# A change to a kernel

A Trainium2 kernel in raw Bass. Each change is traced through the code before it is run; then its result is given, and at the end why.

## The inputs

From the reference program:

~~~python
kernel_name = 'mk_cond_resid_d4_seqx_r8_5b4a4c'
~~~

The reference program's inputs, by name, type and shape:

~~~text
x: float32 [8, 128, 512]
itok_B_0_15: int32 [8]
itok_B_0_7: int32 [8]
itok_B_0_4: int32 [8]
itok_B_2_6: int32 [8]
L0_cond_weight: float32 [16, 512, 512]
L1_cond_W: float32 [512, 512]
L1_cond_Wr: float32 [8, 512]
L1_cond_A: float32 [8, 16, 512]
L1_cond_B: float32 [8, 512, 16]
L2_cond_weight: float32 [512, 512]
L2_cond_bias: float32 [512]
L2_cond_lora_A: float32 [5, 512, 32]
L2_cond_lora_B: float32 [512, 32]
L3_cond_W_gate: float32 [1376, 512]
L3_cond_W_up: float32 [1376, 512]
L3_cond_W_down: float32 [512, 1376]
L3_cond_A_gate: float32 [1, 16, 16, 512]
L3_cond_B_gate: float32 [1, 16, 1376, 16]
L3_cond_A_up: float32 [1, 16, 16, 512]
L3_cond_B_up: float32 [1, 16, 1376, 16]
L3_cond_A_down: float32 [1, 16, 16, 1376]
L3_cond_B_down: float32 [1, 16, 512, 16]
~~~

## The kernel

This version passes the check below. Parts that the changes do not touch are left out, as marked.

~~~python
from contextlib import ExitStack
import concourse.bass as bass
from concourse import mybir
F32 = mybir.dt.float32
F32R = mybir.dt.float32r
I32 = mybir.dt.int32
U32 = mybir.dt.uint32
ALU = mybir.AluOpType
ACT = mybir.ActivationFunctionType
AX_X = mybir.AxisListType.X
P = 128
B, S, D = 8, 128, 512
C = D // P
T = B * S
H = 2
HB = B // H
HT = T // H
E, R = 8, 16
ER = E * R
TM1 = ER + E
R2 = 32
RG = 2 * R
FC = 11
LANG_BIAS = 5.0
SCALING1 = 2.0
SCALING = 0.5
BANK = 512
RAWC = C - 1
KC = C - 1
W0_RING = 3
WD_RING = 4
def bass_four_residual_layers(nc, xT, ids0, ids1, ids2, ids3, w0, w1, aw1, b1, w2, a2, b2, bias2,
                              wgu, agu, sel, bgu, wd, ad, bd, out):
    ctx = ExitStack()
    with ctx:
        base = (nc.sbuf_base + 31) // 32 * 32
        def at(name, off, shape, dt=F32):
            return nc.alloc_sbuf_tensor_at(name, [P, *shape], dt, offset=base + off)
        KB = 1024
        o_xf, o_xb, o_act = 0, 16 * KB, 48 * KB
# ... lines 41 to 44 left out
        o_wgu = 136 * KB
        o_raw = o_wgu + 16 * KB
        o_slot2 = o_raw + 16 * KB
        o_bst = o_slot2 + 8 * KB
# ... lines 49 to 51 left out
        x_f = at("x_f", o_xf, [C, T])
# ... lines 53 to 71 left out
        b2_raw = at("b2_raw", o_bst + 5 * KB, [D])
        b2_hl = at("b2_hl", o_slot2, [2, D], F32R)
        t2_st = at("t2_st", o_w0 + 12 * KB, [T], F32R)
        agu_raw = at("agu_raw", o_w0 + 8 * KB, [B, C, RG])
        agu_hl = at("agu_hl", o_w0, [B, C, 2, RG], F32R)
        t3_uv = at("t3_uv", o_w0 + 16 * KB, [T], F32R)
        t3_st = at("t3_st", o_tp, [2, T], F32R)
        bgu_raw = [at(f"bgu_raw{i}", o_raw + i * 4 * KB, [B // 2, 2, P]) for i in range(2)]
        wgu_raw = [at(f"wgu_raw{i}", o_raw + (8 + i * 4) * KB, [C, 2, P]) for i in range(2)]
        bgu_st = [at(f"bgu_st{i}", o_bst + i * 4 * KB, [B // 2, 2, P], F32R) for i in range(2)]
        wgu_hl = [at(f"wgu_hl{i}", o_wgu + i * 8 * KB, [2, C, 2, P], F32R) for i in range(2)]
        act_hl = at("act_hl", o_act, [FC, 2, T], F32R)
        ad_raw = at("ad_raw", o_act + 80 * KB, [B, FC, R])
        ad_hl = at("ad_hl", o_ad, [B, FC, 2, R], F32R)
        wd_lo_places = [o_slot2, o_slot2 + 4 * KB] + [o_xb + i * 4 * KB for i in range(8)] + [o_bst]
        wd_hl = [at(f"wd_hl{f}", wd_lo_places[f], [2, D], F32R) for f in range(FC)]
        bd_raw = at("bd_raw", o_raw, [B // 2, D])
        bd_st = at("bd_st", o_wgu, [B // 2, D], F32R)
        y_out = [at(f"y_out{i}", o_wgu + (8 + 2 * i) * KB, [D]) for i in range(2)]
        m = [o_misc]
        def own(name, shape, dt=F32):
            n = 4
            for k in shape:
                n *= k
            t = at(name, m[0], shape, dt)
            m[0] += (n + 31) // 32 * 32
            return t
        ident = own("ident", [P])
        wd_raw = [own(f"wd_raw{i}", [D]) for i in range(WD_RING)]
        act_f = [own(f"act_f{i}", [HT]) for i in range(2)]
        td_parts = [own(f"td_parts{i}", [P]) for i in range(2)]
        td_st = [own(f"td_st{i}", [P], F32R) for i in range(2)]
        td_f = [own(f"td_f{i}", [R]) for i in range(2)]
        sel_raw = own("sel_raw", [2 * P + 1])
        sel_r = own("sel_r", [2, P], F32R)
        bias_sb = own("bias_sb", [C])
        lo_rows16 = own("lo_rows16", [1])
        lang_i = own("lang_i", [B], I32)
# ... lines 110 to 121 left out
        bank = [ctx.enter_context(nc.psum_tensor(f"bank{i}", [P, BANK], F32)) for i in range(8)]
        def sem(name):
            return ctx.enter_context(nc.semaphore(name))
# ... lines 125 to 131 left out
        wgu_in = [sem(f"wgu_in{i}") for i in range(2)]
        bgu_in = [sem(f"bgu_in{i}") for i in range(2)]
        ad_in, bd_in = sem("ad_in"), sem("bd_in")
        wd_in = [sem(f"wd_in{i}") for i in range(WD_RING)]
        out_sent = [sem(f"out_sent{i}") for i in range(2)]
        const_step, ident_ready, masks_ready, iota_ready = (sem(n) for n in (
            "const_step", "ident_ready", "masks_ready", "iota_ready"))
        t3_zeroed, td_zeroed = sem("t3_zeroed"), sem("td_zeroed")
# ... lines 140 to 142 left out
        l2_tm, l3_tm, t3_done = sem("l2_tm"), sem("l3_tm"), sem("t3_done")
        main_done = sem("main_done")
        gate_done, up_done = sem("gate_done"), sem("up_done")
        td_done, td_tr, down_done = sem("td_done"), sem("td_tr"), sem("down_done")
        w0_hi, y0_copied, x1_hi = sem("w0_hi"), sem("y0_copied"), sem("x1_hi")
        w12_hi, gap_exp, hg_hi = sem("w12_hi"), sem("gap_exp"), sem("hg_hi")
        x_hi, t2_hi, t3_uv_hi, t3_hi = sem("x_hi"), sem("t2_hi"), sem("t3_uv_hi"), sem("t3_hi")
        sel_copied = sem("sel_copied")
        wgu_hi, bgu_hi, silu_done, act_hi = sem("wgu_hi"), sem("bgu_hi"), sem("silu_done"), sem("act_hi")
        ad_hi, wd_hi, bd_hi = sem("ad_hi"), sem("wd_hi"), sem("bd_hi")
        td_copied, out_copied = sem("td_copied"), sem("out_copied")
        w0_lo, x1_sum, x1_lo = sem("w0_lo"), sem("x1_sum"), sem("x1_lo")
        w12_lo, router_step, gap_ready, h_gated_ready = (sem(n) for n in (
            "w12_lo", "router_step", "gap_ready", "h_gated_ready"))
        hg_lo, x_sum, x_lo = sem("hg_lo"), sem("x_sum"), sem("x_lo")
        t2_lo, t3_uv_lo, t3_lo = sem("t2_lo"), sem("t3_uv_lo"), sem("t3_lo")
        wgu_lo, bgu_ready, act_mul, act_lo = sem("wgu_lo"), sem("bgu_ready"), sem("act_mul"), sem("act_lo")
        ad_lo, wd_lo, bd_ready = sem("ad_lo"), sem("wd_lo"), sem("bd_ready")
        td_sum, td_hi, td_ready = sem("td_sum"), sem("td_hi"), sem("td_ready")
        def w0_landed(b):
            return 16 * (b // W0_RING + (b % W0_RING > 0))
        def number(l, h, o):
            return 8 * (l - 1) + C * h + o
# ... lines 166 to 186 left out
        T3_BLOCKS = [(g, par) for g in range(2) for par in range(2)]
        def t3_block(h, g, par):
            rows = slice(64 * par, 64 * par + 64)
            dst = t3_st[rows, g, h * HT:(h + 1) * HT].rearrange("p (q b s) -> p q b s", b=2, s=S)
            src = bank[2 + g][rows].rearrange("p (q b s) -> p q b s", b=2, s=S)
            return dst[:, :, par], src[:, :, par]
        block = ctx.enter_context(nc.Block())
        @block.sync
        def _(sp):
            def id_of(src, b, last):
                return sp.value_load(src[0:1, b:b + 1], min_val=0, max_val=last)
            sp.dma_start(x_f[:, :, 0:S], xT[0]).then_inc(x_in[0], 16)
            adapter = id_of(ids0, 0, w0.shape[0] - 1)
            for c in range(C):
                sp.dma_start(w0_raw[0][:, c], w0[adapter][:, c * D:(c + 1) * D]).then_inc(w0c_in[c], 16)
            for b in range(1, B):
                sp.dma_start(x_f[:, :, b * S:(b + 1) * S], xT[b]).then_inc(x_in[b], 16)
                adapter = id_of(ids0, b, w0.shape[0] - 1)
                if b == W0_RING:
# ... lines 206 to 228 left out
            for b in range(B):
                sp.dma_start(agu_raw[:, b], agu[adapter3[b]]).then_inc(agu_in, 16)
            def load_gate_up(fc, slot):
                sp.dma_start(wgu_raw[slot][:], wgu[fc]).then_inc(wgu_in[slot], 16)
                for b in range(B):
                    rows = slice(64 * (b % 2), 64 * (b % 2) + 64)
                    sp.dma_start(bgu_raw[slot][rows, b // 2], bgu[adapter3[b], fc]).then_inc(bgu_in[slot], 16)
            sp.wait_ge(w12_lo, nth["w2_3"])
            load_gate_up(0, 0)
            load_gate_up(1, 1)
            with sp.Fori(0, 4) as i:
                for u in range(2):
                    fc = 2 * i + 2 + u
                    sp.wait_ge(wgu_lo, 2 * i + 1 + u)
                    sp.wait_ge(bgu_ready, 2 * i + 1 + u)
                    load_gate_up(fc, u)
            sp.wait_ge(wgu_lo, FC - 2)
            sp.wait_ge(bgu_ready, FC - 2)
            load_gate_up(FC - 1, 0)
            for b in range(B):
                sp.dma_start(ad_raw[:, b], ad[adapter3[b]]).then_inc(ad_in, 16)
            for f in range(FC):
                if f >= WD_RING:
                    sp.wait_ge(wd_lo, f - WD_RING + 1)
                sp.dma_start(wd_raw[f % WD_RING][:], wd[:, f]).then_inc(wd_in[f % WD_RING], 16)
                if f == WD_RING:
                    sp.wait_ge(bgu_ready, FC)
                    sp.wait_ge(wgu_lo, FC)
                    for b in range(B):
                        rows = slice(64 * (b % 2), 64 * (b % 2) + 64)
                        sp.dma_start(bd_raw[rows, b // 2], bd[adapter3[b]]).then_inc(bd_in, 16)
            for b in range(B):
                sp.wait_ge(out_copied, b + 1)
                sp.dma_start(out[b], y_out[b % 2][:]).then_inc(out_sent[b % 2], 16)
            for i in range(2):
                sp.wait_ge(out_sent[i], 16 * B // 2)
        @block.gpsimd
        def _(pool):
            pool.memset(ident[:], 0.0).then_inc(const_step, 1)
            pool.wait_ge(const_step, 1)
            pool.affine_select(out=ident[:], in_=ident[:], compare_op=ALU.not_equal, fill=1.0, base=0,
                               pattern=[[-1, P]], channel_multiplier=1).then_inc(ident_ready, 1)
            pool.iota(iota_e[:], [[1, E]], base=0, channel_multiplier=0,
                      allow_small_or_imprecise_dtypes=True).then_inc(iota_ready, 1)
            pool.memset(td_parts[0][:], 0.0)
            pool.memset(td_parts[1][:], 0.0).then_inc(td_zeroed, 1)
            for b in range(1, B):
                cols = slice(b * S, (b + 1) * S)
                pool.wait_ge(x_in[b], 16)
                pool.tensor_copy(xa[:, 0, 0:KC, cols], x_f[:, 0:KC, cols]).then_inc(x0_hi, 1)
                pool.wait_ge(x0_hi, b)
                pool.tensor_tensor(xa[:, 1, 0:KC, cols], x_f[:, 0:KC, cols],
                                   xa[:, 0, 0:KC, cols].bitcast(F32), ALU.subtract).then_inc(x0_lo, 1)
            pool.wait_ge(l0_tr, B)
            pool.wait_ge(w12_lo, nth["a2"])
            pool.memset(t3_st[:].bitcast(F32), 0.0).then_inc(t3_zeroed, 1)
        @block.scalar
        def _(act):
            def high(dst, src):
                return act.activation(dst, src, ACT.Copy)
            def split_hi(name):
                s, n = split_source[name]
                act.wait_ge(s, n)
                raw, hi, _ = split_views(name)
                high(hi, raw).then_inc(w12_hi, 1)
            def copy_y0(b):
                act.wait_ge(l0_tm, b + 1)
                if b >= 2:
                    act.wait_ge(l0_tr, b - 1)
                act.activation(y0[b % 2][:], bank[b % 2][:], ACT.Copy).then_inc(y0_copied, 1)
            def x1_high(b):
                cols = slice(b * S, (b + 1) * S)
                act.wait_ge(x1_sum, b + 1)
                high(xb[:, 0, :, cols], x_f[:, :, cols]).then_inc(x1_hi, 1)
            for b in range(1, B):
                act.wait_ge(w0_in[b % W0_RING], w0_landed(b))
                if b > W0_RING:
                    act.wait_ge(l0_tm, b - W0_RING + 1)
                high(w0_hl[b % W0_RING][:, 0], w0_raw[b % W0_RING][:, 0:KC]).then_inc(w0_hi, 1)
                if b >= 2:
                    copy_y0(b - 2)
# ... lines 310 to 323 left out
            def router_exp(h):
                act.wait_ge(gap_ready, h + 1)
                act.activation(gap_e[:], gap[:], ACT.Exp).then_inc(gap_exp, 1)
            def hg_high(h):
                act.wait_ge(l1_tr, h + 1)
                high(hg_hl[:, 0, h * HT:(h + 1) * HT], bank[0][:]).then_inc(hg_hi, 1)
            def x_high(l, h, o):
                n = number(l, h, o)
                dst = (xa if l == 1 else xb)[:, 0, o, h * HT:(h + 1) * HT]
                act.wait_ge(x_sum, n + 1)
                high(dst, x_f[:, o, h * HT:(h + 1) * HT]).then_inc(x_hi, 1)
# ... lines 335 to 346 left out
            def t2_high(h):
                act.wait_ge(l2_tm, h + 1)
                act.activation(t2_st[0:2 * R2, h * HT:(h + 1) * HT], bank[h][0:2 * R2], ACT.Copy,
                               scale=SCALING).then_inc(t2_hi, 1)
            def gate_up_hi(fc, slot, uses, free):
                act.wait_ge(wgu_in[slot], 16 * uses)
                if free is not None:
                    act.wait_ge(up_done, free)
                high(wgu_hl[slot][:, 0], wgu_raw[slot][:]).then_inc(wgu_hi, 1)
                act.wait_ge(bgu_in[slot], 16 * B * uses)
                high(bgu_st[slot][:], bgu_raw[slot][:]).then_inc(bgu_hi, 1)
            t2_high(0)
            split_hi("agu")
            act.wait_ge(sel_in, 16)
            high(sel_r[:], sel_raw[:, 0:2 * P].rearrange("p (g m) -> p g m", g=2)).then_inc(sel_copied, 1)
            for o in range(C):
                x_high(2, 0, o)
# ... lines 364 to 368 left out
            def t3_uv_high(h):
                act.wait_ge(l3_tm, h + 1)
                high(t3_uv[0:2 * RG, h * HT:(h + 1) * HT], bank[h][0:2 * RG]).then_inc(t3_uv_hi, 1)
            def t3_high(h):
                act.wait_ge(t3_done, h + 1)
                act.wait_ge(t3_zeroed, 1)
                for g, par in T3_BLOCKS:
                    dst, src = t3_block(h, g, par)
                    high(dst, src).then_inc(t3_hi, 1)
            def silu_and_high(fc, h):
                n = 2 * fc + h
                act.wait_ge(gate_done, n + 1)
                act.activation(act_f[h][:], bank[4 + 2 * h][:], ACT.Silu).then_inc(silu_done, 1)
                act.wait_ge(act_mul, n + 1)
                high(act_hl[:, fc, 0, h * HT:(h + 1) * HT], act_f[h][:]).then_inc(act_hi, 1)
            def down_hi(f):
                act.wait_ge(wd_in[f % WD_RING], 16 * (f // WD_RING + 1))
                high(wd_hl[f][:, 0], wd_raw[f % WD_RING][:]).then_inc(wd_hi, 1)
            t3_uv_high(0)
            t3_high(0)
            t3_uv_high(1)
# ... lines 390 to 392 left out
            with act.Fori(0, 4) as i:
                for u in range(2):
                    fc = 2 * i + 1 + u
                    gate_up_hi(fc + 1, u, i + 2 if u == 0 else i + 2, 4 * i + 2 + 2 * u)
                    for h in range(H):
                        if h == 0:
                            act.wait_ge(act_lo, 2 * fc - 1)
                        else:
                            act.wait_ge(act_lo, 2 * fc)
                        silu_and_high(fc, h)
            act.wait_ge(ad_in, 16 * B)
            high(ad_hl[:, :, :, 0], ad_raw[:]).then_inc(ad_hi, 1)
            gate_up_hi(FC - 1, 0, 6, 2 * (FC - 2))
            for fc in (FC - 2, FC - 1):
                down_hi(fc - (FC - 2))
                for h in range(H):
                    act.wait_ge(act_lo, 2 * fc - 1 + h)
                    silu_and_high(fc, h)
            act.wait_ge(up_done, 2 * FC)
            for f in range(2, FC):
                down_hi(f)
            act.wait_ge(bd_in, 16 * B)
            high(bd_st[:], bd_raw[:]).then_inc(bd_hi, 1)
            def td_copy(b):
                act.wait_ge(td_tr, b + 1)
                act.activation(td_st[b % 2][:], bank[2 + b % 2][:, 0:S], ACT.Copy,
                               scale=SCALING).then_inc(td_copied, 1)
            def out_copy(b):
                act.wait_ge(down_done, b + 1)
                if b >= 2:
                    act.wait_ge(out_sent[b % 2], 16 * (b // 2))
                act.activation(y_out[b % 2][:], bank[4 + b % 4][:], ACT.Copy).then_inc(out_copied, 1)
            for b in range(B):
                td_copy(b)
                if b < B - 1:
                    out_copy(b)
            out_copy(B - 1)
        @block.vector
        def _(dve):
            def low(dst, src, hi):
                return dve.tensor_tensor(dst, src, hi.bitcast(F32), ALU.subtract)
            def split_lo(name):
                raw, hi, lo = split_views(name)
                dve.wait_ge(w12_hi, nth[name])
                low(lo, raw, hi).then_inc(w12_lo, 1)
            def x1_add(b):
                cols = slice(b * S, (b + 1) * S)
                dve.wait_ge(l0_tr, b + 1)
                dve.tensor_tensor(x_f[:, :, cols], bank[2 + b % 2][:].rearrange("p (c t) -> p c t", c=C),
                                  x_f[:, :, cols], ALU.add).then_inc(x1_sum, 1)
            def x1_low(b):
                cols = slice(b * S, (b + 1) * S)
                dve.wait_ge(x1_hi, b + 1)
                low(xb[:, 1, :, cols], x_f[:, :, cols], xb[:, 0, :, cols]).then_inc(x1_lo, 1)
            for q in range(4):
                last = dve.memset(lo_rows16[32 * q:32 * q + 32], -1.0 * (q % 2))
            last.then_inc(masks_ready, 1)
            for b in range(1, B):
                dve.wait_ge(w0_hi, b)
# ... lines 452 to 460 left out
            def step(ins):
                steps[0] += 1
                ins.then_inc(router_step, 1)
                dve.wait_ge(router_step, steps[0])
# ... lines 465 to 514 left out
            def hg_low(h):
                cols = slice(h * HT, (h + 1) * HT)
                dve.wait_ge(hg_hi, h + 1)
                low(hg_hl[:, 1, cols], bank[0][:], hg_hl[:, 0, cols]).then_inc(hg_lo, 1)
# ... lines 519 to 528 left out
            def x_low(l, h, o):
                cols = slice(h * HT, (h + 1) * HT)
                xs = xa if l == 1 else xb
                dve.wait_ge(x_hi, number(l, h, o) + 1)
                low(xs[:, 1, o, cols], x_f[:, o, cols], xs[:, 0, o, cols]).then_inc(x_lo, 1)
# ... lines 534 to 560 left out
            def gate_up_lo(fc, slot, n):
                dve.wait_ge(wgu_hi, n)
                low(wgu_hl[slot][:, 1], wgu_raw[slot][:], wgu_hl[slot][:, 0]).then_inc(wgu_lo, 1)
                dve.wait_ge(bgu_hi, n)
                dve.scalar_tensor_tensor(out=bgu_st[slot][:], in0=bgu_st[slot][:].bitcast(F32),
                                         scalar=lo_rows16[:, 0:1], in1=bgu_raw[slot][:],
                                         op0=ALU.mult, op1=ALU.add).then_inc(bgu_ready, 1)
# ... lines 568 to 574 left out
            def t3_uv_low(h):
                cols = slice(h * HT, (h + 1) * HT)
                dve.wait_ge(t3_uv_hi, h + 1)
                low(t3_uv[2 * RG:4 * RG, cols], bank[h][0:2 * RG], t3_uv[0:2 * RG, cols]).then_inc(t3_uv_lo, 1)
            def t3_low(h):
                if h == 0:
                    dve.wait_ge(sel_in, 16)
                for i, (g, par) in enumerate(T3_BLOCKS):
                    dst, src = t3_block(h, g, par)
                    dve.wait_ge(t3_hi, 4 * h + i + 1)
                    dve.scalar_tensor_tensor(out=dst, in0=dst.bitcast(F32),
                                             scalar=sel_raw[64 * par:64 * par + 64, 2 * P:2 * P + 1],
                                             in1=src, op0=ALU.mult, op1=ALU.add).then_inc(t3_lo, 1)
            def mul_and_low(fc, h):
                n = 2 * fc + h
                cols = slice(h * HT, (h + 1) * HT)
                dve.wait_ge(silu_done, n + 1)
                dve.wait_ge(up_done, n + 1)
                dve.tensor_tensor(act_f[h][:], bank[5 + 2 * h][:], act_f[h][:], ALU.mult).then_inc(act_mul, 1)
                dve.wait_ge(act_hi, n + 1)
                low(act_hl[:, fc, 1, cols], act_f[h][:], act_hl[:, fc, 0, cols]).then_inc(act_lo, 1)
            def down_lo(f):
                dve.wait_ge(wd_hi, f + 1)
                low(wd_hl[f][:, 1], wd_raw[f % WD_RING][:], wd_hl[f][:, 0]).then_inc(wd_lo, 1)
            t3_uv_low(0)
            t3_low(0)
            t3_uv_low(1)
# ... lines 602 to 604 left out
            with dve.Fori(0, 4) as i:
                for u in range(2):
                    fc = 2 * i + 1 + u
                    gate_up_lo(fc + 1, u, fc + 2)
                    for h in range(H):
                        mul_and_low(fc, h)
            dve.wait_ge(ad_hi, 1)
            low(ad_hl[:, :, :, 1], ad_raw[:], ad_hl[:, :, :, 0]).then_inc(ad_lo, 1)
            gate_up_lo(FC - 1, 0, FC)
            for fc in (FC - 2, FC - 1):
                down_lo(fc - (FC - 2))
                for h in range(H):
                    mul_and_low(fc, h)
            for f in range(2, FC):
                down_lo(f)
            dve.wait_ge(bd_hi, 1)
            dve.scalar_tensor_tensor(out=bd_st[:], in0=bd_st[:].bitcast(F32), scalar=lo_rows16[:, 0:1],
                                     in1=bd_raw[:], op0=ALU.mult, op1=ALU.add).then_inc(bd_ready, 1)
            dve.wait_ge(td_zeroed, 1)
            for b in range(B):
                dve.wait_ge(td_done, b + 1)
                cols = bank[b % 2][:, 0:2 * R].rearrange("p (k r) -> p r k", k=2)
                dve.tensor_reduce(td_f[b % 2][:], cols, AX_X, ALU.add).then_inc(td_sum, 1)
                part = td_parts[b % 2][:, 64 * (b % 2):64 * (b % 2) + 64]
                part = part.rearrange("p (d k r) -> p d k r", d=2, k=2)
                t = td_f[b % 2][:].unsqueeze(1).to_broadcast([P, 2, R])
                dve.wait_ge(td_sum, b + 1)
                if b >= 2:
                    dve.wait_ge(td_tr, b - 1)
                dve.tensor_copy(part[:, :, 0].bitcast(F32R), t).then_inc(td_hi, 1)
                dve.wait_ge(td_hi, b + 1)
                low(part[:, :, 1], t, part[:, :, 0]).then_inc(td_ready, 1)
        @block.tensor
        def _(pe):
            def transposes(dst, srcs):
                for k, src in enumerate(srcs):
                    ins = pe.transpose(dst[:, k * P:(k + 1) * P], src, ident[:])
                return ins
            def transpose_y0(b):
                pe.wait_ge(y0_copied, b + 1)
                if b >= 2:
                    pe.wait_ge(x1_sum, b - 1)
                transposes(bank[2 + b % 2], [y0[b % 2][:, c * P:(c + 1) * P] for c in range(C)]).then_inc(l0_tr, 1)
            for b in range(B):
# ... lines 649 to 657 left out
                else:
                    pe.wait_ge(w0_in[b % W0_RING], w0_landed(b))
                    pe.matmul(bank[b % 2][:], x_f[:, RAWC, cols], raw[:, RAWC], start=True,
                              stop=False).then_inc(w0_raw_used, 1)
                    pe.wait_ge(x0_lo, b)
                    pe.wait_ge(w0_lo, b)
# ... lines 664 to 693 left out
            def split_product(dst, w_hi, w_lo, x, h, start, stop):
                cols = slice(h * HT, (h + 1) * HT)
                pe.matmul(dst, w_hi, x[0][:, cols], start=start, stop=False)
                pe.matmul(dst, w_hi, x[1][:, cols], start=False, stop=False)
                return pe.matmul(dst, w_lo, x[0][:, cols], start=False, stop=stop)
# ... lines 699 to 707 left out
            def lora1(h, o):
                n = number(1, h, o)
                cols = slice(o * P, (o + 1) * P)
                split_product(bank[4 + n % 4][:], b1_hl[:, 0, cols], b1_hl[:, 1, cols],
                              (hg_hl[:, 0], hg_hl[:, 1]), h, False, True).then_inc(main_done, 1)
# ... lines 713 to 735 left out
            def delta2(h, o):
                for k in range(2):
                    ins = pe.matmul(bank[4 + number(2, h, o) % 4][:], b2_hl[:, k, o * P:(o + 1) * P],
                                    t2_st[:, h * HT:(h + 1) * HT], start=False, stop=(k == 1))
                ins.then_inc(main_done, 1)
# ... lines 741 to 753 left out
            def thin3(h):
                pe.wait_ge(x_lo, number(2, h, C - 1) + 1)
                thin(h, agu_hl, xb).then_inc(l3_tm, 1)
# ... lines 757 to 764 left out
            def gate_up_main(g, h, slot):
                for c in range(C):
                    hl = wgu_hl[slot]
                    split_product(bank[4 + 2 * h + g][:], hl[:, 0, c, g], hl[:, 1, c, g],
                                  (xb[:, 0, c], xb[:, 1, c]), h, c == 0, False)
            def gate_up_lora(g, h, slot):
                for q in range(2):
                    pair = 2 * h + q
                    ins = pe.matmul(bank[4 + 2 * h + g][:, q * 2 * S:(q + 1) * 2 * S], bgu_st[slot][:, pair, g],
                                    t3_st[:, g, pair * 2 * S:(pair + 1) * 2 * S], start=False, stop=(q == 1))
                ins.then_inc(up_done if g else gate_done, 1)
# ... lines 776 to 782 left out
            thin3(1)
            pe.wait_ge(bgu_ready, 1)
            pe.wait_ge(t3_lo, 4)
            for g in range(2):
# ... lines 787 to 793 left out
            with pe.Fori(0, (FC - 1) // 2) as i:
                for u in range(2):
                    fc = 2 * i + 1 + u
                    slot = 1 - u
                    pe.wait_ge(wgu_lo, fc + 1)
                    pe.wait_ge(bgu_ready, fc + 1)
                    for h in range(H):
                        pe.wait_ge(silu_done, 2 * fc - 1 + h)
                        gate_up_main(0, h, slot)
                        gate_up_lora(0, h, slot)
                        pe.wait_ge(act_mul, 2 * fc - 1 + h)
                        gate_up_main(1, h, slot)
                        gate_up_lora(1, h, slot)
            def act_tile(b, f, k):
                return act_hl[:, f, k, b * S:(b + 1) * S]
            def rank_product(b, f, k):
                return pe.matmul(bank[b % 2][:, 0:2 * R], act_tile(b, f, k), ad_hl[:, b, f],
                                 start=(f == 0 and k == 0), stop=(f == FC - 1 and k == 1))
            def transpose_td(b):
                pe.wait_ge(td_ready, b + 1)
                if b >= 2:
                    pe.wait_ge(td_copied, b - 1)
                transposes(bank[2 + b % 2], [td_parts[b % 2][:]]).then_inc(td_tr, 1)
            def finish(b):
                if b == 0:
                    pe.wait_ge(bd_ready, 1)
                pe.wait_ge(td_copied, b + 1)
                pe.matmul(bank[4 + b % 4][:], td_st[b % 2][:], bd_st[:, b // 2], start=False,
                          stop=True).then_inc(down_done, 1)
            pe.wait_ge(ad_lo, 1)
            for b in range(B):
                dst = bank[4 + b % 4][:]
                last = b == B - 1
                pe.wait_ge(act_lo, 2 * FC - 1 + (b >= HB))
                pe.wait_ge(act_mul, 2 * FC)
                if b >= 4:
                    pe.wait_ge(out_copied, b - 3)
                for c in range(C):
                    pe.matmul(dst[:, c * P:(c + 1) * P], x_f[:, c, b * S:(b + 1) * S], ident[:],
                              start=(c == 0), stop=False, is_transpose=True)
                if b >= 2:
                    pe.wait_ge(td_sum, b - 1)
                if last:
                    for f in range(FC):
                        for k in range(2):
                            ins = rank_product(b, f, k)
                    ins.then_inc(td_done, 1)
                for f in range(FC):
                    if b == 0:
                        pe.wait_ge(wd_lo, f + 1)
                    pe.matmul(dst, act_tile(b, f, 0), wd_hl[f][:, 0], start=False, stop=False)
                    pe.matmul(dst, act_tile(b, f, 0), wd_hl[f][:, 1], start=False, stop=False)
                    if not last:
                        rank_product(b, f, 0)
                    pe.matmul(dst, act_tile(b, f, 1), wd_hl[f][:, 0], start=False, stop=False)
                    if not last:
                        ins = rank_product(b, f, 1)
                    if b >= 1 and f == 3:
                        transpose_td(b - 1)
                    if b >= 1 and f == 6:
                        finish(b - 1)
                    if last and f == 8:
                        transpose_td(b)
                if not last:
                    ins.then_inc(td_done, 1)
            finish(B - 1)
def kernel(**inputs):
    import numpy as np
    import concourse.bacc as bacc
    from concourse import mybir as mb
    from concourse.bass_utils import run_bass_kernel_spmd as run
    a = {k: np.asarray(v) for k, v in inputs.items()}
    def chunked(w):
        *lead, k, n = w.shape
        return np.moveaxis(w.reshape(*lead, k // P, P, n), -3, -2)
    def padded(w, axis):
        shape = list(w.shape)
        shape[axis] = FC * P
        z = np.zeros(shape, w.dtype)
        z[tuple(slice(0, n) for n in w.shape)] = w
        return z
    def stacked(w, copies):
        *lead, r, n = w.shape
        return np.broadcast_to(w[..., None, :, :], (*lead, copies, r, n)).reshape(*lead, copies * r, n)
    def rank_sums():
        row, col = np.arange(P), np.arange(2 * P)
        same = ((row[:, None] // R % 2) == (col // P)) & ((row[:, None] % R) == (col % R))
        part = -(row // R % 2)[:, None]
        return np.concatenate([same * SCALING, part], axis=1).astype(np.float32)
    t = lambda w: np.swapaxes(w, -1, -2)
    w_sq = lambda w: chunked(t(w)).reshape(P, C, C, P).transpose(0, 2, 1, 3)
    gu = lambda g, u: np.stack([g, u], axis=-2)
    bg, bu = (padded(t(a[f"L3_cond_B_{n}"][0]), 2).reshape(16, R, FC, P) for n in ("gate", "up"))
    wg, wu = (chunked(padded(t(a[f"L3_cond_W_{n}"]), 1)).reshape(P, C, FC, P) for n in ("gate", "up"))
    arrays = {
        "xT": chunked(t(a["x"])),
        "ids0": a["itok_B_0_15"][None], "ids1": a["itok_B_0_7"], "ids2": a["itok_B_0_4"][None],
        "ids3": a["itok_B_2_6"][None],
        "w0": chunked(t(a["L0_cond_weight"])).reshape(16, P, C * D),
        "w1": w_sq(a["L1_cond_W"]),
        "aw1": chunked(np.concatenate([t(a["L1_cond_A"].reshape(ER, D)), t(a["L1_cond_Wr"])], axis=1)),
        "b1": np.swapaxes(a["L1_cond_B"], 1, 2).reshape(ER, D),
        "w2": w_sq(a["L2_cond_weight"]),
        "a2": chunked(a["L2_cond_lora_A"]),
        "b2": stacked(t(a["L2_cond_lora_B"]), 4),
        "bias2": a["L2_cond_bias"].reshape(C, P).T,
        "wgu": gu(wg, wu).transpose(2, 0, 1, 3, 4),
        "agu": chunked(np.concatenate([t(a["L3_cond_A_gate"][0]), t(a["L3_cond_A_up"][0])], axis=2)),
        "sel": rank_sums(),
        "bgu": stacked(gu(bg, bu).transpose(0, 2, 1, 3, 4).reshape(16, FC, R, 2 * P), 4),
        "wd": chunked(padded(t(a["L3_cond_W_down"]), 0)),
        "ad": chunked(padded(t(a["L3_cond_A_down"][0]), 1)),
        "bd": stacked(t(a["L3_cond_B_down"][0]), 4),
    }
    nc = bacc.Bacc("TRN2", target_bir_lowering=False, num_devices=1, dynamic_dma_scratch_size=1024)
    feed, args = {}, []
    for name, v in arrays.items():
        v = np.ascontiguousarray(v)
        feed[f"in_{name}"] = v
        args.append(nc.dram_tensor(f"in_{name}", v.shape, mb.dt.from_np(v.dtype), kind="ExternalInput").ap())
    out = nc.dram_tensor("out_0", (B, S, D), mb.dt.float32, kind="ExternalOutput").ap()
    bass_four_residual_layers(nc, *args, out)
    return run(nc, [feed], core_ids=[0]).results[0]["out_0"]
~~~

## The check

Each version is built for the chip and then run in the instruction-level simulator with its race detector on. The run must end, and the outputs must be finite and agree with the reference within bounds. A version can fail by a data race, a semaphore race, a deadlock, NaN or inf, wrong values, a read of memory that it has not written, or a refusal by the build. The simulator fills memory that was never written with NaN and refuses most reads of bytes that still belong to an earlier tile.

## Change 1, to the kernel above

~~~diff
--- before.py
+++ after.py
@@ -28,7 +28,6 @@
 RAWC = C - 1
 KC = C - 1
 W0_RING = 3
-WD_RING = 4
 def bass_four_residual_layers(nc, xT, ids0, ids1, ids2, ids3, w0, w1, aw1, b1, w2, a2, b2, bias2,
                               wgu, agu, sel, bgu, wd, ad, bd, out):
     ctx = ExitStack()
@@ -72,6 +71,7 @@
         b2_raw = at("b2_raw", o_bst + 5 * KB, [D])
         b2_hl = at("b2_hl", o_slot2, [2, D], F32R)
         t2_st = at("t2_st", o_w0 + 12 * KB, [T], F32R)
+        sel_r = at("sel_r", o_slot2 + 4 * KB, [2, P], F32R)
         agu_raw = at("agu_raw", o_w0 + 8 * KB, [B, C, RG])
         agu_hl = at("agu_hl", o_w0, [B, C, 2, RG], F32R)
         t3_uv = at("t3_uv", o_w0 + 16 * KB, [T], F32R)
@@ -81,13 +81,13 @@
         bgu_st = [at(f"bgu_st{i}", o_bst + i * 4 * KB, [B // 2, 2, P], F32R) for i in range(2)]
         wgu_hl = [at(f"wgu_hl{i}", o_wgu + i * 8 * KB, [2, C, 2, P], F32R) for i in range(2)]
         act_hl = at("act_hl", o_act, [FC, 2, T], F32R)
+        act_f = [at(f"act_f{i}", o_slot2 + i * 2 * KB, [HT]) for i in range(2)]
         ad_raw = at("ad_raw", o_act + 80 * KB, [B, FC, R])
         ad_hl = at("ad_hl", o_ad, [B, FC, 2, R], F32R)
-        wd_lo_places = [o_slot2, o_slot2 + 4 * KB] + [o_xb + i * 4 * KB for i in range(8)] + [o_bst]
-        wd_hl = [at(f"wd_hl{f}", wd_lo_places[f], [2, D], F32R) for f in range(FC)]
+        td_st = at("td_st", o_slot2 + 4 * KB, [T], F32R)
+        td_odd = [at(f"td_odd{i}", o_slot2 + i * KB, [HB // 2, S], F32R) for i in range(H)]
         bd_raw = at("bd_raw", o_raw, [B // 2, D])
-        bd_st = at("bd_st", o_wgu, [B // 2, D], F32R)
-        y_out = [at(f"y_out{i}", o_wgu + (8 + 2 * i) * KB, [D]) for i in range(2)]
+        bd_hl = at("bd_hl", o_bst, [2, B // 2, D], F32R)
         m = [o_misc]
         def own(name, shape, dt=F32):
             n = 4
@@ -97,13 +97,11 @@
             m[0] += (n + 31) // 32 * 32
             return t
         ident = own("ident", [P])
-        wd_raw = [own(f"wd_raw{i}", [D]) for i in range(WD_RING)]
-        act_f = [own(f"act_f{i}", [HT]) for i in range(2)]
-        td_parts = [own(f"td_parts{i}", [P]) for i in range(2)]
-        td_st = [own(f"td_st{i}", [P], F32R) for i in range(2)]
-        td_f = [own(f"td_f{i}", [R]) for i in range(2)]
+        wd_own = own("wd_own", [FC, P])
+        wd_raw = [wd_own, at("wd_raw1", o_raw + 8 * KB, [FC, P]), wd_own, at("wd_raw3", o_xb + 22 * KB, [FC, P])]
+        wd_hl = [own("wd_hl0", [2, FC, P], F32R), at("wd_hl1", o_xb, [2, FC, P], F32R),
+                 at("wd_hl2", o_xb + 11 * KB, [2, FC, P], F32R), at("wd_hl3", o_wgu, [2, FC, P], F32R)]
         sel_raw = own("sel_raw", [2 * P + 1])
-        sel_r = own("sel_r", [2, P], F32R)
         bias_sb = own("bias_sb", [C])
         lo_rows16 = own("lo_rows16", [1])
         lang_i = own("lang_i", [B], I32)
@@ -132,8 +130,8 @@
         wgu_in = [sem(f"wgu_in{i}") for i in range(2)]
         bgu_in = [sem(f"bgu_in{i}") for i in range(2)]
         ad_in, bd_in = sem("ad_in"), sem("bd_in")
-        wd_in = [sem(f"wd_in{i}") for i in range(WD_RING)]
-        out_sent = [sem(f"out_sent{i}") for i in range(2)]
+        wd_in = [sem(f"wd_in{o}") for o in range(C)]
+        out_sent = sem("out_sent")
         const_step, ident_ready, masks_ready, iota_ready = (sem(n) for n in (
             "const_step", "ident_ready", "masks_ready", "iota_ready"))
         t3_zeroed, td_zeroed = sem("t3_zeroed"), sem("td_zeroed")
@@ -143,22 +141,20 @@
         l2_tm, l3_tm, t3_done = sem("l2_tm"), sem("l3_tm"), sem("t3_done")
         main_done = sem("main_done")
         gate_done, up_done = sem("gate_done"), sem("up_done")
-        td_done, td_tr, down_done = sem("td_done"), sem("td_tr"), sem("down_done")
+        td_done, down_done = sem("td_done"), sem("down_done")
         w0_hi, y0_copied, x1_hi = sem("w0_hi"), sem("y0_copied"), sem("x1_hi")
         w12_hi, gap_exp, hg_hi = sem("w12_hi"), sem("gap_exp"), sem("hg_hi")
         x_hi, t2_hi, t3_uv_hi, t3_hi = sem("x_hi"), sem("t2_hi"), sem("t3_uv_hi"), sem("t3_hi")
         sel_copied = sem("sel_copied")
         wgu_hi, bgu_hi, silu_done, act_hi = sem("wgu_hi"), sem("bgu_hi"), sem("silu_done"), sem("act_hi")
-        ad_hi, wd_hi, bd_hi = sem("ad_hi"), sem("wd_hi"), sem("bd_hi")
-        td_copied, out_copied = sem("td_copied"), sem("out_copied")
+        ad_hi, down_hi, td_hi = sem("ad_hi"), sem("down_hi"), sem("td_hi")
         w0_lo, x1_sum, x1_lo = sem("w0_lo"), sem("x1_sum"), sem("x1_lo")
         w12_lo, router_step, gap_ready, h_gated_ready = (sem(n) for n in (
             "w12_lo", "router_step", "gap_ready", "h_gated_ready"))
         hg_lo, x_sum, x_lo = sem("hg_lo"), sem("x_sum"), sem("x_lo")
         t2_lo, t3_uv_lo, t3_lo = sem("t2_lo"), sem("t3_uv_lo"), sem("t3_lo")
         wgu_lo, bgu_ready, act_mul, act_lo = sem("wgu_lo"), sem("bgu_ready"), sem("act_mul"), sem("act_lo")
-        ad_lo, wd_lo, bd_ready = sem("ad_lo"), sem("wd_lo"), sem("bd_ready")
-        td_sum, td_hi, td_ready = sem("td_sum"), sem("td_hi"), sem("td_ready")
+        ad_lo, down_lo, td_lo, x3_sum = sem("ad_lo"), sem("down_lo"), sem("td_lo"), sem("x3_sum")
         def w0_landed(b):
             return 16 * (b // W0_RING + (b % W0_RING > 0))
         def number(l, h, o):
@@ -190,6 +186,18 @@
             dst = t3_st[rows, g, h * HT:(h + 1) * HT].rearrange("p (q b s) -> p q b s", b=2, s=S)
             src = bank[2 + g][rows].rearrange("p (q b s) -> p q b s", b=2, s=S)
             return dst[:, :, par], src[:, :, par]
+        down_splits = {
+            "wd_0": (wd_in[0], 16, wd_raw[0], wd_hl[0]), "wd_1": (wd_in[1], 16, wd_raw[1], wd_hl[1]),
+            "bd": (bd_in, 16 * B, bd_raw, bd_hl),
+            "wd_2": (wd_in[2], 16, wd_raw[2], wd_hl[2]), "wd_3": (wd_in[3], 16, wd_raw[3], wd_hl[3])}
+        down_nth = {name: i + 1 for i, name in enumerate(down_splits)}
+        def td_block(h, par):
+            def of_parity(t):
+                return t.rearrange("p (q b s) -> p q b s", b=2, s=S)[:, :, par]
+            cols = slice(h * HT, (h + 1) * HT)
+            first = 64 * par
+            return (of_parity(bank[h][0:2 * R]), of_parity(td_st[first:first + 2 * R, cols]),
+                    of_parity(td_st[first + 2 * R:first + 4 * R, cols]))
         block = ctx.enter_context(nc.Block())
         @block.sync
         def _(sp):
@@ -247,21 +255,23 @@
             load_gate_up(FC - 1, 0)
             for b in range(B):
                 sp.dma_start(ad_raw[:, b], ad[adapter3[b]]).then_inc(ad_in, 16)
-            for f in range(FC):
-                if f >= WD_RING:
-                    sp.wait_ge(wd_lo, f - WD_RING + 1)
-                sp.dma_start(wd_raw[f % WD_RING][:], wd[:, f]).then_inc(wd_in[f % WD_RING], 16)
-                if f == WD_RING:
-                    sp.wait_ge(bgu_ready, FC)
-                    sp.wait_ge(wgu_lo, FC)
-                    for b in range(B):
-                        rows = slice(64 * (b % 2), 64 * (b % 2) + 64)
-                        sp.dma_start(bd_raw[rows, b // 2], bd[adapter3[b]]).then_inc(bd_in, 16)
+            sp.dma_start(wd_raw[0][:], wd[0]).then_inc(wd_in[0], 16)
+            sp.wait_ge(wgu_lo, FC)
+            sp.wait_ge(bgu_ready, FC)
+            sp.dma_start(wd_raw[1][:], wd[1]).then_inc(wd_in[1], 16)
             for b in range(B):
-                sp.wait_ge(out_copied, b + 1)
-                sp.dma_start(out[b], y_out[b % 2][:]).then_inc(out_sent[b % 2], 16)
-            for i in range(2):
-                sp.wait_ge(out_sent[i], 16 * B // 2)
+                rows = slice(64 * (b % 2), 64 * (b % 2) + 64)
+                sp.dma_start(bd_raw[rows, b // 2], bd[adapter3[b]]).then_inc(bd_in, 16)
+            sp.wait_ge(down_lo, down_nth["wd_0"])
+            sp.dma_start(wd_raw[2][:], wd[2]).then_inc(wd_in[2], 16)
+            sp.wait_ge(up_done, 2 * FC)
+            sp.dma_start(wd_raw[3][:], wd[3]).then_inc(wd_in[3], 16)
+            for h in range(H):
+                for o in range(C):
+                    sp.wait_ge(x3_sum, C * h + o + 1)
+                    cols = slice(h * HT, (h + 1) * HT)
+                    sp.dma_start(out[o, :, cols], x_f[:, o, cols]).then_inc(out_sent, 16)
+            sp.wait_ge(out_sent, 16 * H * C)
         @block.gpsimd
         def _(pool):
             pool.memset(ident[:], 0.0).then_inc(const_step, 1)
@@ -270,8 +280,6 @@
                                pattern=[[-1, P]], channel_multiplier=1).then_inc(ident_ready, 1)
             pool.iota(iota_e[:], [[1, E]], base=0, channel_multiplier=0,
                       allow_small_or_imprecise_dtypes=True).then_inc(iota_ready, 1)
-            pool.memset(td_parts[0][:], 0.0)
-            pool.memset(td_parts[1][:], 0.0).then_inc(td_zeroed, 1)
             for b in range(1, B):
                 cols = slice(b * S, (b + 1) * S)
                 pool.wait_ge(x_in[b], 16)
@@ -282,6 +290,8 @@
             pool.wait_ge(l0_tr, B)
             pool.wait_ge(w12_lo, nth["a2"])
             pool.memset(t3_st[:].bitcast(F32), 0.0).then_inc(t3_zeroed, 1)
+            pool.wait_ge(t3_done, 2)
+            pool.memset(td_st[:].bitcast(F32), 0.0).then_inc(td_zeroed, 1)
         @block.scalar
         def _(act):
             def high(dst, src):
@@ -381,9 +391,17 @@
                 act.activation(act_f[h][:], bank[4 + 2 * h][:], ACT.Silu).then_inc(silu_done, 1)
                 act.wait_ge(act_mul, n + 1)
                 high(act_hl[:, fc, 0, h * HT:(h + 1) * HT], act_f[h][:]).then_inc(act_hi, 1)
-            def down_hi(f):
-                act.wait_ge(wd_in[f % WD_RING], 16 * (f // WD_RING + 1))
-                high(wd_hl[f][:, 0], wd_raw[f % WD_RING][:]).then_inc(wd_hi, 1)
+            def down_split_hi(name):
+                s, n, raw, hl = down_splits[name]
+                act.wait_ge(s, n)
+                high(hl[:, 0], raw[:]).then_inc(down_hi, 1)
+            def td_high(h):
+                act.wait_ge(td_done, h + 1)
+                act.wait_ge(td_zeroed, 1)
+                for par in range(2):
+                    src, dst, _ = td_block(h, par)
+                    act.activation(dst, src, ACT.Copy, scale=SCALING).then_inc(td_hi, 1)
+                act.activation(td_odd[h][0:2 * R], src, ACT.Copy, scale=SCALING).then_inc(td_hi, 1)
             t3_uv_high(0)
             t3_high(0)
             t3_uv_high(1)
@@ -403,30 +421,19 @@
             act.wait_ge(ad_in, 16 * B)
             high(ad_hl[:, :, :, 0], ad_raw[:]).then_inc(ad_hi, 1)
             gate_up_hi(FC - 1, 0, 6, 2 * (FC - 2))
+            down_split_hi("wd_0")
             for fc in (FC - 2, FC - 1):
-                down_hi(fc - (FC - 2))
                 for h in range(H):
                     act.wait_ge(act_lo, 2 * fc - 1 + h)
                     silu_and_high(fc, h)
             act.wait_ge(up_done, 2 * FC)
-            for f in range(2, FC):
-                down_hi(f)
-            act.wait_ge(bd_in, 16 * B)
-            high(bd_st[:], bd_raw[:]).then_inc(bd_hi, 1)
-            def td_copy(b):
-                act.wait_ge(td_tr, b + 1)
-                act.activation(td_st[b % 2][:], bank[2 + b % 2][:, 0:S], ACT.Copy,
-                               scale=SCALING).then_inc(td_copied, 1)
-            def out_copy(b):
-                act.wait_ge(down_done, b + 1)
-                if b >= 2:
-                    act.wait_ge(out_sent[b % 2], 16 * (b // 2))
-                act.activation(y_out[b % 2][:], bank[4 + b % 4][:], ACT.Copy).then_inc(out_copied, 1)
-            for b in range(B):
-                td_copy(b)
-                if b < B - 1:
-                    out_copy(b)
-            out_copy(B - 1)
+            down_split_hi("wd_1")
+            down_split_hi("bd")
+            act.wait_ge(act_lo, 2 * FC)
+            td_high(0)
+            down_split_hi("wd_2")
+            down_split_hi("wd_3")
+            td_high(1)
         @block.vector
         def _(dve):
             def low(dst, src, hi):
@@ -593,9 +600,22 @@
                 dve.tensor_tensor(act_f[h][:], bank[5 + 2 * h][:], act_f[h][:], ALU.mult).then_inc(act_mul, 1)
                 dve.wait_ge(act_hi, n + 1)
                 low(act_hl[:, fc, 1, cols], act_f[h][:], act_hl[:, fc, 0, cols]).then_inc(act_lo, 1)
-            def down_lo(f):
-                dve.wait_ge(wd_hi, f + 1)
-                low(wd_hl[f][:, 1], wd_raw[f % WD_RING][:], wd_hl[f][:, 0]).then_inc(wd_lo, 1)
+            def down_split_lo(name):
+                _, _, raw, hl = down_splits[name]
+                dve.wait_ge(down_hi, down_nth[name])
+                low(hl[:, 1], raw[:], hl[:, 0]).then_inc(down_lo, 1)
+            def td_low(h):
+                dve.wait_ge(td_hi, 3 * h + 3)
+                for par in range(2):
+                    src, hi, lo = td_block(h, par)
+                    if par == 1:
+                        hi = td_odd[h][0:2 * R]
+                    dve.scalar_tensor_tensor(out=lo, in0=src, scalar=SCALING, in1=hi.bitcast(F32), op0=ALU.mult,
+                                             op1=ALU.subtract).then_inc(td_lo, 1)
+            def x3_add(h, o):
+                dst = x_f[:, o, h * HT:(h + 1) * HT]
+                dve.wait_ge(down_done, C * h + o + 1)
+                dve.tensor_tensor(dst, bank[4 + o][:], dst, ALU.add).then_inc(x3_sum, 1)
             t3_uv_low(0)
             t3_low(0)
             t3_uv_low(1)
@@ -611,29 +631,20 @@
             dve.wait_ge(ad_hi, 1)
             low(ad_hl[:, :, :, 1], ad_raw[:], ad_hl[:, :, :, 0]).then_inc(ad_lo, 1)
             gate_up_lo(FC - 1, 0, FC)
+            down_split_lo("wd_0")
             for fc in (FC - 2, FC - 1):
-                down_lo(fc - (FC - 2))
                 for h in range(H):
                     mul_and_low(fc, h)
-            for f in range(2, FC):
-                down_lo(f)
-            dve.wait_ge(bd_hi, 1)
-            dve.scalar_tensor_tensor(out=bd_st[:], in0=bd_st[:].bitcast(F32), scalar=lo_rows16[:, 0:1],
-                                     in1=bd_raw[:], op0=ALU.mult, op1=ALU.add).then_inc(bd_ready, 1)
-            dve.wait_ge(td_zeroed, 1)
-            for b in range(B):
-                dve.wait_ge(td_done, b + 1)
-                cols = bank[b % 2][:, 0:2 * R].rearrange("p (k r) -> p r k", k=2)
-                dve.tensor_reduce(td_f[b % 2][:], cols, AX_X, ALU.add).then_inc(td_sum, 1)
-                part = td_parts[b % 2][:, 64 * (b % 2):64 * (b % 2) + 64]
-                part = part.rearrange("p (d k r) -> p d k r", d=2, k=2)
-                t = td_f[b % 2][:].unsqueeze(1).to_broadcast([P, 2, R])
-                dve.wait_ge(td_sum, b + 1)
-                if b >= 2:
-                    dve.wait_ge(td_tr, b - 1)
-                dve.tensor_copy(part[:, :, 0].bitcast(F32R), t).then_inc(td_hi, 1)
-                dve.wait_ge(td_hi, b + 1)
-                low(part[:, :, 1], t, part[:, :, 0]).then_inc(td_ready, 1)
+            down_split_lo("wd_1")
+            down_split_lo("bd")
+            td_low(0)
+            down_split_lo("wd_2")
+            down_split_lo("wd_3")
+            for o in range(C):
+                x3_add(0, o)
+            td_low(1)
+            for o in range(C):
+                x3_add(1, o)
         @block.tensor
         def _(pe):
             def transposes(dst, srcs):
@@ -804,59 +815,45 @@
                         pe.wait_ge(act_mul, 2 * fc - 1 + h)
                         gate_up_main(1, h, slot)
                         gate_up_lora(1, h, slot)
-            def act_tile(b, f, k):
-                return act_hl[:, f, k, b * S:(b + 1) * S]
-            def rank_product(b, f, k):
-                return pe.matmul(bank[b % 2][:, 0:2 * R], act_tile(b, f, k), ad_hl[:, b, f],
-                                 start=(f == 0 and k == 0), stop=(f == FC - 1 and k == 1))
-            def transpose_td(b):
-                pe.wait_ge(td_ready, b + 1)
-                if b >= 2:
-                    pe.wait_ge(td_copied, b - 1)
-                transposes(bank[2 + b % 2], [td_parts[b % 2][:]]).then_inc(td_tr, 1)
-            def finish(b):
-                if b == 0:
-                    pe.wait_ge(bd_ready, 1)
-                pe.wait_ge(td_copied, b + 1)
-                pe.matmul(bank[4 + b % 4][:], td_st[b % 2][:], bd_st[:, b // 2], start=False,
-                          stop=True).then_inc(down_done, 1)
-            pe.wait_ge(ad_lo, 1)
-            for b in range(B):
-                dst = bank[4 + b % 4][:]
-                last = b == B - 1
-                pe.wait_ge(act_lo, 2 * FC - 1 + (b >= HB))
-                pe.wait_ge(act_mul, 2 * FC)
-                if b >= 4:
-                    pe.wait_ge(out_copied, b - 3)
-                for c in range(C):
-                    pe.matmul(dst[:, c * P:(c + 1) * P], x_f[:, c, b * S:(b + 1) * S], ident[:],
-                              start=(c == 0), stop=False, is_transpose=True)
-                if b >= 2:
-                    pe.wait_ge(td_sum, b - 1)
-                if last:
+            def down_ranks(h):
+                pe.wait_ge(act_lo, 2 * FC - 1 + h)
+                for j in range(HB):
+                    b = HB * h + j
                     for f in range(FC):
                         for k in range(2):
-                            ins = rank_product(b, f, k)
-                    ins.then_inc(td_done, 1)
+                            ins = pe.matmul(bank[h][0:2 * R, j * S:(j + 1) * S],
+                                            ad_hl[:, b, f].rearrange("p k r -> p (k r)"),
+                                            act_hl[:, f, k, b * S:(b + 1) * S],
+                                            start=(f == 0 and k == 0), stop=(f == FC - 1 and k == 1))
+                ins.then_inc(td_done, 1)
+            def down_main(h, o):
+                pe.wait_ge(down_lo, down_nth[f"wd_{o}"])
+                if h == 0:
+                    pe.wait_ge(act_mul, 2 * FC - 1 + o // 2)
+                else:
+                    pe.wait_ge(x3_sum, o + 1)
                 for f in range(FC):
-                    if b == 0:
-                        pe.wait_ge(wd_lo, f + 1)
-                    pe.matmul(dst, act_tile(b, f, 0), wd_hl[f][:, 0], start=False, stop=False)
-                    pe.matmul(dst, act_tile(b, f, 0), wd_hl[f][:, 1], start=False, stop=False)
-                    if not last:
-                        rank_product(b, f, 0)
-                    pe.matmul(dst, act_tile(b, f, 1), wd_hl[f][:, 0], start=False, stop=False)
-                    if not last:
-                        ins = rank_product(b, f, 1)
-                    if b >= 1 and f == 3:
-                        transpose_td(b - 1)
-                    if b >= 1 and f == 6:
-                        finish(b - 1)
-                    if last and f == 8:
-                        transpose_td(b)
-                if not last:
-                    ins.then_inc(td_done, 1)
-            finish(B - 1)
+                    split_product(bank[4 + o][:], wd_hl[o][:, 0, f], wd_hl[o][:, 1, f],
+                                  (act_hl[:, f, 0], act_hl[:, f, 1]), h, f == 0, False)
+            def down_lora(h, o):
+                for q in range(2):
+                    pair = 2 * h + q
+                    for k in range(2):
+                        ins = pe.matmul(bank[4 + o][:, q * 2 * S:(q + 1) * 2 * S],
+                                        bd_hl[:, k, pair, o * P:(o + 1) * P],
+                                        td_st[:, pair * 2 * S:(pair + 1) * 2 * S], start=False,
+                                        stop=(q == 1 and k == 1))
+                ins.then_inc(down_done, 1)
+            pe.wait_ge(ad_lo, 1)
+            for h in range(H):
+                down_ranks(h)
+                for o in range(C):
+                    down_main(h, o)
+                    if h == 0 and o == 0:
+                        pe.wait_ge(down_lo, down_nth["bd"])
+                    if o == 0:
+                        pe.wait_ge(td_lo, 2 * h + 2)
+                    down_lora(h, o)
 def kernel(**inputs):
     import numpy as np
     import concourse.bacc as bacc
@@ -901,7 +898,7 @@
         "agu": chunked(np.concatenate([t(a["L3_cond_A_gate"][0]), t(a["L3_cond_A_up"][0])], axis=2)),
         "sel": rank_sums(),
         "bgu": stacked(gu(bg, bu).transpose(0, 2, 1, 3, 4).reshape(16, FC, R, 2 * P), 4),
-        "wd": chunked(padded(t(a["L3_cond_W_down"]), 0)),
+        "wd": chunked(padded(t(a["L3_cond_W_down"]), 0)).reshape(P, FC, C, P).transpose(2, 0, 1, 3),
         "ad": chunked(padded(t(a["L3_cond_A_down"][0]), 1)),
         "bd": stacked(t(a["L3_cond_B_down"][0]), 4),
     }
@@ -911,6 +908,7 @@
         v = np.ascontiguousarray(v)
         feed[f"in_{name}"] = v
         args.append(nc.dram_tensor(f"in_{name}", v.shape, mb.dt.from_np(v.dtype), kind="ExternalInput").ap())
-    out = nc.dram_tensor("out_0", (B, S, D), mb.dt.float32, kind="ExternalOutput").ap()
+    out = nc.dram_tensor("out_0", (C, P, T), mb.dt.float32, kind="ExternalOutput").ap()
     bass_four_residual_layers(nc, *args, out)
-    return run(nc, [feed], core_ids=[0]).results[0]["out_0"]
+    y = run(nc, [feed], core_ids=[0]).results[0]["out_0"]
+    return np.ascontiguousarray(y.reshape(D, B, S).transpose(1, 2, 0))
~~~

### Trace

1. Hunks in order.
 - `WD_RING` goes.
 - `sel_r` moves to `o_slot2 + 4 KB`; `act_f` to `o_slot2`; `td_st [T]` at `o_slot2 + 4 KB`; `td_odd` at `o_slot2`; `bd_hl` at `o_bst`.
 - `wd_raw`/`wd_hl` become four column blocks in owned memory, `o_raw`, `o_xb` and `o_wgu`.
 - Semaphores: `wd_in` by output block, one `out_sent`, new `down_hi`, `down_lo`, `td_lo`, `x3_sum`.
 - New `down_splits` and `td_block`.
 - SP: new load order and stores straight from `x_f`. Pool: `td_parts` memsets go, a `td_st` memset comes.
 - ACT, DVE, PE: down projection transposed, banks 0, 1 and 4 to 7. Host: `wd` and `out_0` relaid.

2. Placement in KB from base: `x_f` 0-16, `xb` 16-48, `act_hl` 11*2*1024*4 = 88 KB at 48-136, `o_wgu` 136, `o_raw` 152, `o_slot2` 168, `o_bst` 176. Each `wd_raw` is 11*128*4 = 5632 B and each `wd_hl` is 11264 B. So `wd_hl1` takes xb+0..11, `wd_hl2` xb+11..22, `wd_raw3` xb+22..27.5, `wd_hl3` wgu+0..11, `wd_raw1` raw+8..13.5, and `bd_raw` raw+0..8. None of these meet.

3. `bd_hl` is 2*4*512*4 = 16 KB at `o_bst`, where `bgu_st` took 8. What lies in the next 8 KB? The offsets `o_tp`, `o_ad` and `o_misc` are left out. If `t3_st` (8 KB) follows, its last reader is `gate_up_lora`; the ACT half follows `act.wait_ge(up_done, 2 * FC)`, and DVE's half follows `down_hi`. If `ad_hl` were there, it would be overwritten; the printed lines do not decide this.

4. Owned space. Out: 8192 (`wd_raw`) + 4096 (`act_f`) + 1024 (`td_parts`) + 1024 (`td_st`) + 128 (`td_f`) + 1024 (`sel_r`) = 15488. In: 5632 + 11264 = 16896. Growth is 1408 B. The total needs left-out lines, so it cannot be formed.

5. Loads. `wd_raw[0]` has fresh owned bytes. `wd_raw[1]` and `bd_raw` follow `wgu_lo >= 11` and `bgu_ready >= 11`; each DVE low waited for its ACT high, so both readers of the raw tiles are finished. `wd_raw[2]` shares `wd_own` with block 0 and waits for `down_lo >= 1`, after both splits. `wd_raw[3]` lands on `xb` after `up_done >= 22`, the last reader. Each `wd_in` has one DMA; `bd_in` is waited at 128, its full total.

6. Do the split writes hit live data? `wd_hl1`, `wd_hl2` (xb) and `wd_hl3` (wgu) are all written after ACT's `up_done >= 22`. The Trainium skill's TensorE page says matmuls complete in program order, so every earlier gate/up read is finished. The DVE halves inherit this through `down_hi`.

7. `act_f` over `b2_hl` (slot2+0..4): the first Silu waits for `gate_done`, which PE raises after all `delta2` matmuls, so `b2_hl` is dead. Reuse waits for `act_lo >= 2fc-1+h`, as before.

8. `sel_r` at slot2+4..5: ACT writes it after `t2_high(0)` and the `agu` high split, and `sum_ranks` reads it. Earlier tenants of these bytes are in left-out declarations. The later tenant `td_st` is zeroed by Pool after `t3_done >= 2`, that is, after both rank sums. `t3_high` uses `t3_done` as h+1, so 2 is the full count.

9. `td_odd[0]`, `td_odd[1]` at slot2+0..1 and 1..2 lie inside `act_f[0]`. ACT waits `act_lo >= 22` before `td_high(0)`, after DVE's last read of `act_f`. That wait closes the overlap.

10. Ranks. h=0 waits `act_lo >= 21`: n=20 is fc 10, h 0, so every h=0 column is written. For j=0..3, bank 0 rows 0:32 take columns j*128..; each j starts a group after the previous group ended. Does the second `start` spoil j=0? The PSUM page says it clears bits, not data, and j=0 gets no more adds. Last trip: h=1, j=3, b=7, bank 1, `act_lo >= 22`.

11. `td_block`: source `[32, 2, 128]`; par 0 goes to rows 0-31 (high) and 32-63 (low), par 1 to 64-95 and 96-127. Starts are multiples of 32. ACT increments `td_hi` three times per h and DVE waits 3, then 6. For par 1 DVE takes `in1` from `td_odd` at partition 0; the only other tensor is PSUM, so no SBUF pair starts in different quadrants and there is one PSUM input. ACT ends its bank read before DVE starts.

12. Values. Rank rows are (k, r) for high and low `ad`; high and low copies give four 16-row blocks, matching `bd` stacked four times. Scale 0.5 is applied once: low = 0.5*src - high. The other parity's rows come from the zero memset, awaited by `td_zeroed`. `down_lora` adds `bd` high and low for pair 2h+q. The product is complete.

13. `down_main(0,o)`: banks 4, 5 wait `act_mul >= 21` and banks 6, 7 wait 22. Those cover the up reads of banks 5 and 7, and the Silu reads of 4 and 6 come before each multiply. `start` at f=0 covers all 512 columns, so LoRA adds onto set bits. For h=1, `x3_sum >= o+1` frees bank 4+o. Tiles are `[128,128]` by `[128,512]`.

14. Is there a circular wait? `down_nth`: wd_0 1, wd_1 2, bd 3, wd_2 4, wd_3 5. DVE after the last multiply: wd_1, bd, `td_low(0)` (needs `td_done` 1, raised before any main), wd_2, wd_3, adds 0-3, `td_low(1)`, adds 4-7. PE's main(0,0) needs 1 and lora(0,0) needs 3 and `td_lo` 2; main(0,3) needs 5. PE reaches ranks(1) without needing `td_high(1)`. Then main(1,0) needs `x3_sum` 1 and lora(1,0) `td_lo` 4, which DVE reaches after four adds. `down_done` runs to 8, `x3_sum` to 8. No cycle appears.

15. `td_high(1)` writes `td_st` columns 512-1023 and `down_lora(0, o)` reads 0-511, so they are disjoint.

16. Output: `x3_add` adds the bank onto the residual `x_f` in place; SP stores after `x3_sum >= 4h+o+1`. Eight DMAs share `out_sent`, with the only wait at 128. Host: `wd` becomes (C,P,FC,P), matching `wd[o]`; (C,P,T) reshapes to (D,B,S), then (B,S,D). Correct.

17. Weighing. No fault follows from the printed lines. Unproven are the bytes behind `o_bst`, `sel_r`'s earlier tenants and the 1408 B growth. The riskiest new accesses are the `td_odd` and `wd_hl` overlays, closed by `act.wait_ge(act_lo, 2 * FC)` and `act.wait_ge(up_done, 2 * FC)`. The forecast is a pass.

Verdict before the run: it passes the check (chance of passing: 77 in 100).

### Result

The version passed the check.

## Why change 1 passed

A near version failed with a data race:

~~~text
PsumBankConflict: PSUM bank conflict (core 0): DVE READ(bank0) and the earlier Activation READ(bank0) both use PSUM bank 0, partitions 0-31, and nothing orders them: the earlier instruction is Activation instruction #142 and engine DVE is only synchronized with Activation instructions through #140.
Prior Instruction I-1283 : ACT Activation out=[dt.float32r@td_odd0_97_set:[[256, 32], [1, 256]]] in=[dt.float32@bank0_set+128:[[512, 32], [256, 2], [1, 128]], 0, 0.5, 0] func=ActivationFunctionType.Copy  update:S[td_hi]++1
[cut]
~~~

From that version to this one:

~~~diff
--- before.py
+++ after.py
@@ -606,10 +606,8 @@
                 low(hl[:, 1], raw[:], hl[:, 0]).then_inc(down_lo, 1)
             def td_low(h):
+                dve.wait_ge(td_hi, 3 * h + 3)
                 for par in range(2):
                     src, hi, lo = td_block(h, par)
-                    if par == 0:
-                        dve.wait_ge(td_hi, 3 * h + 1)
-                    else:
-                        dve.wait_ge(td_hi, 3 * h + 3)
+                    if par == 1:
                         hi = td_odd[h][0:2 * R]
                     dve.scalar_tensor_tensor(out=lo, in0=src, scalar=SCALING, in1=hi.bitcast(F32), op0=ALU.mult,
~~~

The easiest place to break is PSUM bank `h`, rows 0-31. `td_high` reads it three times: the par 0 copy, the par 1 copy, and the `td_odd` copy that re-reads the odd columns. Each adds one to `td_hi`. `td_low` then reads the same bank and rows. `dve.wait_ge(td_hi, 3 * h + 3)` before the loop, 3 then 6, puts all three ACT reads before the first DVE read.

The near version let par 0 go at `3 * h + 1`, after the first copy only. The message says DVE was synchronized with Activation only through #140 and conflicted with #142, whose output is `td_odd0`. #140 is likely the par 0 copy. Its par 0 data was ready and its columns differ from those `td_odd` reads, but the bank and rows are the same. The deciding rule is on the PSUM skill page: two engines may not access one bank and 32-partition quadrant at once, reads against reads included, disjoint columns too. The message enforces the same rule.

On the other side, the first ACT read waits for `td_done`, raised by the last rank matmul. The next rank group uses the other bank.

On a chip. No chip run of this version is shown, and a pass in the simulator leaves that open.

The trace in hindsight. The forecast was right. Step 11 decided it: three `td_hi` increments per half, a wait of 3 then 6, and "ACT ends its bank read before DVE starts". It did not state the read-against-read bank rule, and step 17 ranked the `td_odd` and `wd_hl` overlays as riskier. Steps 3, 4 and 8 left placement open because lines are left out; the pass settles that `bd_hl` and `sel_r` harm nothing the check detects and that the 1408 B fit. Step 7 leaned on partly unprinted order before the first `gate_done`.

To carry over. When one engine reads a PSUM bank several times and another engine then reads it, count every read of that bank and quadrant in the wait, not only the one that produced the needed data.
